# Edge-table counting one-hots shared out over VectorE, GpSimd and ScalarE, and VectorE instructions merged in the edge stage

A Trainium2 kernel in raw Bass, reviewed for correctness before it was run.

## The reference

~~~python
import numpy as np
import jax
import jax.numpy as jnp
def _softmax(x, axis=-1):
    return jax.nn.softmax(x, axis=axis)
def _gelu(x):
    return jax.nn.gelu(x, approximate=True)
def _silu(x):
    return jax.nn.silu(x)
def _sigmoid(x):
    return jax.nn.sigmoid(x)
def _layernorm(x, axis=-1, eps=1e-05):
    m = jnp.mean(x, axis=axis, keepdims=True)
    v = jnp.var(x, axis=axis, keepdims=True)
    return (x - m) / jnp.sqrt(v + eps)
def _scatter_add(tgt, idx, src, axis=0):
    return tgt.at[idx].add(src)
def _segment_sum(src, seg, n):
    return jax.ops.segment_sum(src, seg, n)
kernel_name = 'mk_gnn_preln_d1_gnn_r8_7d2c9c'
def setup_inputs(seed: int=0):
    np.random.seed(seed)
    _w = jnp.asarray
    def _rec_inputs():
        import jax
        import jax.numpy as jnp
        _gk = jax.random.key(seed)
        x = -0.000202 + 1 * jax.random.normal(jax.random.fold_in(_gk, 1), (6250, 128), jnp.float32)
        src = jax.random.randint(jax.random.fold_in(_gk, 2), (100000,), 0, 6250, jnp.int32)
        dst = jnp.minimum((6250 * jax.random.uniform(jax.random.fold_in(_gk, 3), (100000,)) ** 2.0).astype(jnp.int32), 49999)
        _o = jnp.argsort(dst, stable=True)
        src = src[_o]
        dst = dst[_o]
        edge_type_8 = jax.random.randint(jax.random.fold_in(_gk, 12), (100000,), 0, 8, jnp.int32)
        node_type_8 = jax.random.randint(jax.random.fold_in(_gk, 13), (6250,), 0, 8, jnp.int32)
        return (x, src, dst, edge_type_8, node_type_8)
    x, src, dst, edge_type_8, node_type_8 = _rec_inputs()
    def _L0_gnn_setup():
        import jax, jax.numpy as jnp
        import numpy as np
        N = 6250
        E = 50000
        HID = 128
        H = 8
        HS = HID // H
        TN = 8
        R = 8
        L = 2
        OUT = 128
        EPS = 1e-05
        SQRT_D = float(np.sqrt(HS))
        def typed_linear(x, types, W):
            out = jnp.zeros((x.shape[0], W.shape[-1]), x.dtype)
            for t in range(W.shape[0]):
                out = out + jnp.where((types == t)[:, None], x @ W[t], 0.0)
            return out
        def rel_apply(h, etype, W):
            out = jnp.zeros_like(h)
            for r in range(W.shape[1]):
                out = out + jnp.where((etype == r)[:, None, None], jnp.einsum('ehi,hio->eho', h, W[:, r]), 0.0)
            return out
        def gt_layer(x, src, dst, ntype, etype, Wk, Wq, Wv, Wa, pri, Watt, Wmsg, skip, g, b):
            n = x.shape[0]
            k = typed_linear(x, ntype, Wk).reshape(n, H, HS)
            q = typed_linear(x, ntype, Wq).reshape(n, H, HS)
            v = typed_linear(x, ntype, Wv).reshape(n, H, HS)
            k_j, q_i, v_j = (k[src], q[dst], v[src])
            kw = rel_apply(k_j, etype, Watt)
            a = (kw * q_i).sum(-1) * pri[:, etype].T / SQRT_D
            amax = jax.ops.segment_max(a, dst, num_segments=n)
            ex = jnp.exp(a - amax[dst])
            den = jax.ops.segment_sum(ex, dst, num_segments=n)
            alpha = ex / (den[dst] + 1e-16)
            m = rel_apply(v_j, etype, Wmsg)
            agg = jax.ops.segment_sum(alpha[..., None] * m, dst, num_segments=n)
            out = jax.nn.silu(typed_linear(agg.reshape(n, HID), ntype, Wa))
            al = jax.nn.sigmoid(skip[ntype])[:, None]
            out = out * al + x * (1.0 - al)
            mu = out.mean(-1, keepdims=True)
            var = ((out - mu) ** 2).mean(-1, keepdims=True)
            return (out - mu) / jnp.sqrt(var + EPS) * g + b
        key = jax.random.key(seed)
        ks = jax.random.split(key, 12)
        s = 1.0 / np.sqrt(HID)
        sh = 1.0 / np.sqrt(HS)
        return {'x': jax.random.normal(ks[0], (N, HID), jnp.float32), 'edge_index': jax.random.randint(ks[1], (2, E), 0, N, dtype=jnp.int32), 'ntype': jax.random.randint(ks[2], (N,), 0, TN, dtype=jnp.int32), 'etype': jax.random.randint(ks[3], (E,), 0, R, dtype=jnp.int32), 'Wk': jax.random.normal(ks[4], (L, TN, HID, HID), jnp.float32) * s, 'Wq': jax.random.normal(ks[5], (L, TN, HID, HID), jnp.float32) * s, 'Wv': jax.random.normal(ks[6], (L, TN, HID, HID), jnp.float32) * s, 'Wa': jax.random.normal(ks[7], (L, TN, HID, HID), jnp.float32) * s, 'pri': jnp.ones((L, H, R), jnp.float32), 'Watt': jax.random.normal(ks[8], (L, H, R, HS, HS), jnp.float32) * sh, 'Wmsg': jax.random.normal(ks[9], (L, H, R, HS, HS), jnp.float32) * sh, 'skip': jnp.ones((L, TN), jnp.float32), 'ln_g': jnp.ones((L, HID), jnp.float32), 'ln_b': jnp.zeros((L, HID), jnp.float32), 'Wff': jax.random.normal(ks[10], (HID, OUT), jnp.float32) * s, 'bff': jnp.zeros((OUT,), jnp.float32)}
    _L0_gnn_all = _L0_gnn_setup()
    _L0_gnn_in = {k: v for k, v in _L0_gnn_all.items() if k in ('Wk', 'Wq', 'Wv', 'Wa', 'pri', 'Watt', 'Wmsg', 'skip', 'ln_g', 'ln_b', 'Wff', 'bff')}
    del _L0_gnn_all
    return {'x': x, 'src': src, 'dst': dst, 'edge_type_8': edge_type_8, 'node_type_8': node_type_8, 'L0_gnn_Wk': _L0_gnn_in['Wk'], 'L0_gnn_Wq': _L0_gnn_in['Wq'], 'L0_gnn_Wv': _L0_gnn_in['Wv'], 'L0_gnn_Wa': _L0_gnn_in['Wa'], 'L0_gnn_pri': _L0_gnn_in['pri'], 'L0_gnn_Watt': _L0_gnn_in['Watt'], 'L0_gnn_Wmsg': _L0_gnn_in['Wmsg'], 'L0_gnn_skip': _L0_gnn_in['skip'], 'L0_gnn_ln_g': _L0_gnn_in['ln_g'], 'L0_gnn_ln_b': _L0_gnn_in['ln_b'], 'L0_gnn_Wff': _L0_gnn_in['Wff'], 'L0_gnn_bff': _L0_gnn_in['bff']}
def reference(x, src, dst, edge_type_8, node_type_8, L0_gnn_Wk, L0_gnn_Wq, L0_gnn_Wv, L0_gnn_Wa, L0_gnn_pri, L0_gnn_Watt, L0_gnn_Wmsg, L0_gnn_skip, L0_gnn_ln_g, L0_gnn_ln_b, L0_gnn_Wff, L0_gnn_bff):
    import jax
    import jax.numpy as jnp
    def _L0_gnn_ref(x, edge_index, ntype, etype, Wk, Wq, Wv, Wa, pri, Watt, Wmsg, skip, ln_g, ln_b, Wff, bff):
        import jax, jax.numpy as jnp
        import numpy as np
        N = 6250
        E = 50000
        HID = 128
        H = 8
        HS = HID // H
        TN = 8
        R = 8
        L = 2
        OUT = 128
        EPS = 1e-05
        SQRT_D = float(np.sqrt(HS))
        def typed_linear(x, types, W):
            out = jnp.zeros((x.shape[0], W.shape[-1]), x.dtype)
            for t in range(W.shape[0]):
                out = out + jnp.where((types == t)[:, None], x @ W[t], 0.0)
            return out
        def rel_apply(h, etype, W):
            out = jnp.zeros_like(h)
            for r in range(W.shape[1]):
                out = out + jnp.where((etype == r)[:, None, None], jnp.einsum('ehi,hio->eho', h, W[:, r]), 0.0)
            return out
        def gt_layer(x, src, dst, ntype, etype, Wk, Wq, Wv, Wa, pri, Watt, Wmsg, skip, g, b):
            n = x.shape[0]
            k = typed_linear(x, ntype, Wk).reshape(n, H, HS)
            q = typed_linear(x, ntype, Wq).reshape(n, H, HS)
            v = typed_linear(x, ntype, Wv).reshape(n, H, HS)
            k_j, q_i, v_j = (k[src], q[dst], v[src])
            kw = rel_apply(k_j, etype, Watt)
            a = (kw * q_i).sum(-1) * pri[:, etype].T / SQRT_D
            amax = jax.ops.segment_max(a, dst, num_segments=n)
            ex = jnp.exp(a - amax[dst])
            den = jax.ops.segment_sum(ex, dst, num_segments=n)
            alpha = ex / (den[dst] + 1e-16)
            m = rel_apply(v_j, etype, Wmsg)
            agg = jax.ops.segment_sum(alpha[..., None] * m, dst, num_segments=n)
            out = jax.nn.silu(typed_linear(agg.reshape(n, HID), ntype, Wa))
            al = jax.nn.sigmoid(skip[ntype])[:, None]
            out = out * al + x * (1.0 - al)
            mu = out.mean(-1, keepdims=True)
            var = ((out - mu) ** 2).mean(-1, keepdims=True)
            return (out - mu) / jnp.sqrt(var + EPS) * g + b
        src, dst = (edge_index[0], edge_index[1])
        emb = x
        for l in range(L):
            emb = gt_layer(emb, src, dst, ntype, etype, Wk[l], Wq[l], Wv[l], Wa[l], pri[l], Watt[l], Wmsg[l], skip[l], ln_g[l], ln_b[l])
        return emb @ Wff + bff
    edge_index = jnp.stack([src, dst])
    h = jnp.maximum(_layernorm(x, axis=-1), 0.0)
    x = x + _L0_gnn_ref(h, edge_index, node_type_8, edge_type_8, L0_gnn_Wk, L0_gnn_Wq, L0_gnn_Wv, L0_gnn_Wa, L0_gnn_pri, L0_gnn_Watt, L0_gnn_Wmsg, L0_gnn_skip, L0_gnn_ln_g, L0_gnn_ln_b, L0_gnn_Wff, L0_gnn_bff)
    return x
_drawn_inputs = setup_inputs
def setup_inputs(seed=0):
    import zlib
    import numpy as np
    out = dict(_drawn_inputs(seed))
    spreads = {'L0_gnn_pri': (1.0, 0.2),
     'L0_gnn_skip': (1.0, 0.2),
     'L0_gnn_ln_g': (1.0, 0.2),
     'L0_gnn_ln_b': (0.0, 0.1),
     'L0_gnn_bff': (0.0, 0.1)}
    factors = {}
    for name, (base, spread) in spreads.items():
        noise = np.random.default_rng([zlib.crc32(name.encode()), seed]).standard_normal(out[name].shape)
        drawn = base * np.exp(spread * noise) if base else spread * noise
        out[name] = jnp.asarray(drawn.astype(out[name].dtype))
    for name, factor in factors.items():
        out[name] = (out[name] * factor).astype(out[name].dtype)
    return out
~~~

## The kernel before

This version passed the check below.

Parts that the change does not touch are left out, as marked.

~~~python
import concourse.bass as bass
from concourse import mybir
from contextlib import ExitStack
F32 = mybir.dt.float32
BF16 = mybir.dt.bfloat16
I32 = mybir.dt.int32
ALU = mybir.AluOpType
ACT = mybir.ActivationFunctionType
AX = mybir.AxisListType
P = 128
N = 6250
E = 100000
D = 128
H = 8
HS = D // H
TN = 8
R = 8
L = 2
NT = 50
NP = NT * P
G = 14
GH = G * H
B = 56
U = 4
T = B * G
EP = T * P
Q = 112
K7 = T // Q
W = K7 * P
NB = 16
BIG = 1e30
EPS = 1e-5
XW = D + 2
# ... lines 34 to 42 left out
def constants(nc, sb, sem):
# ... lines 44 to 54 left out
    with nc.Block() as block:
        @block.gpsimd
        def _(pool):
            g = nc.gpsimd
            g.memset(c["ones"][:, :], 1.0).then_inc(made, 1)
            g.iota(c["type_iota_i"][:, :], [[1, P]], base=0, channel_multiplier=0).then_inc(made, 1)
            pool.wait_ge(made, 2)
# ... lines 62 to 76 left out
        def _(dve):
# ... lines 78 to 80 left out
            nc.vector.tensor_reduce(c["head_of_row"][:, :],
                                    c["ident"][0:GH, 0:GH].rearrange("p (g h) -> p h g", h=H),
                                    axis=AX.X, op=ALU.add).then_inc(copied, 1)
    return c
def edge_lists(nc, sem, dst, src, etype, edge_dst, edge_key, unsorted):
# ... lines 86 to 89 left out
    with ExitStack() as st:
        sb = lambda n, s, d=F32: st.enter_context(nc.sbuf_tensor(n, s, d))
# ... lines 92 to 94 left out
        ps = st.enter_context(nc.psum_tensor("l_ps", [1, 1], F32))
        with nc.Block() as block:
# ... lines 97 to 110 left out
            def _(dve):
# ... lines 112 to 118 left out
                v.scalar_tensor_tensor(out=srcs[:, :], in0=srcs[:, :], scalar=float(R), in1=rels[:, :],
                                       op0=ALU.mult, op1=ALU.add).then_inc(keyed, 1)
                dve.wait_ge(loaded, 112)
                v.tensor_tensor(falls[:, :], prev[:, :], dsts[:, :], ALU.is_gt).then_inc(counted, 1)
                dve.wait_ge(counted, 1)
                v.reduce_sum(count[:, :], falls[:, :], axis=AX.X).then_inc(counted, 1)
                dve.wait_ge(summed, 1)
                v.tensor_copy(unsorted[:, :], ps[:, :]).then_inc(counted, 1)
            @block.tensor
            def _(pe):
                pe.wait_ge(filled, 5)
                pe.wait_ge(counted, 2)
                nc.tensor.matmul(ps[:, :], count[:, :], one[:, :], start=True, stop=True).then_inc(summed, 1)
def edge_sort(nc, c, sem, edge_dst, edge_key, unsorted, slots):
    s = Signals(sem, "sort")
    C1, C2 = 10, 6
    with ExitStack() as st:
        sb = lambda n, sh, d=F32: st.enter_context(nc.sbuf_tensor(f"s_{n}", sh, d))
# ... lines 137 to 142 left out
        ps = st.enter_context(nc.psum_tensor("s_ps", [P, P], F32))
        ps1 = st.enter_context(nc.psum_tensor("s_ps1", [P, 1], F32))
# ... lines 145 to 150 left out
        with nc.Block() as block:
            @block.sync
            def _(sp):
                with where_unsorted(sp):
                    sp.dma_start(dst[:, :], by_edge(edge_dst[1:EP + 1])).then_inc(s["loaded"], 16)
                    sp.dma_start(key[:, :], by_edge(edge_key)).then_inc(s["loaded"], 16)
                    sp.wait_ge(s["dv"], 1)
                    sp.dma_start(by_node, zero[:, :]).then_inc(s["slots"], 16)
                    sp.wait_ge(s["put"], 16 * T)
                    sp.dma_start(count[:, :], by_node).then_inc(s["loaded"], 16)
                    sp.wait_ge(s["dv"], 4 + T * C1 + 3)
                    sp.dma_start(by_node, run[:, :]).then_inc(s["slots"], 16)
                    sp.wait_ge(s["slots"], 32)
            @block.vector
            def _(dve):
                v = nc.vector
                def chain(at):
                    k = [0]
                    def then(ins, wait=True):
                        k[0] += 1
                        ins.then_inc(s["dv"], 1)
                        if wait:
                            dve.wait_ge(s["dv"], at + k[0])
                    return then
                with where_unsorted(dve):
# ... lines 176 to 202 left out
                    with dve.Fori(0, T) as t:
# ... lines 204 to 211 left out
                        then(v.tensor_scalar(to1[:, :], place[:, :], 1.0, None, ALU.add), wait=False)
                    v.memset(zero[:, :], 0.0).then_inc(s["dv"], 1)
            @block.tensor
            def _(pe):
                with where_unsorted(pe):
                    with pe.Fori(0, T) as t:
                        pe.wait_ge(s["dv"], t * C1 + 7)
                        nc.tensor.matmul(ps[:, :], c["ones"][:, :], diag[:, :], start=True, stop=True).then_inc(s["pe"], 1)
                    pe.wait_ge(s["dv"], 4 + T * C1 + 1)
                    nc.tensor.matmul(ps1[:, :], c["before"][:, :], run[:, NT - 1:NT], start=True, stop=True).then_inc(s["pe"], 1)
            @block.gpsimd
            def _(pool):
# ... lines 224 to 227 left out
                with where_unsorted(pool):
                    pool.wait_ge(s["slots"], 16)
                    ready()
                    with pool.Fori(0, T) as t:
                        pool.wait_ge(s["dv"], t * C1 + 6)
                        ready()
                        g.indirect_dma_start(out=held[:, :], out_offset=None, in_=slots[:, :], in_offset=at(idx)).then_inc(s["got"], 16)
                        pool.wait_ge(s["dv"], t * C1 + (4 + C1))
                        ready()
                        g.indirect_dma_start(out=slots[:, :], out_offset=at(idx), in_=total[:, :], in_offset=None).then_inc(s["put"], 16)
# ... lines 238 to 241 left out
                    with pool.Fori(0, T) as t:
                        pool.wait_ge(s["dv"], t * C2 + (4 + T * C1 + 4))
                        ready()
                        g.indirect_dma_start(out=held[:, :], out_offset=None, in_=slots[:, :], in_offset=at(idx)).then_inc(s["got"], 16)
                        pool.wait_ge(s["dv"], t * C2 + (4 + T * C1 + 3 + C2))
                        ready()
                        g.indirect_dma_start(out=edge_dst.rearrange("(e o) -> e o", o=1), out_offset=at(to1), in_=idx[:, :],
# ... lines 249 to 255 left out
def edge_tables(nc, c, sem, x, ntype, edge_dst, edge_key, tab, scratch):
    s = Signals(sem, "tables")
    with ExitStack() as st:
        sb = lambda n, sh, d=F32: st.enter_context(nc.sbuf_tensor(n, sh, d))
        cur, prev, key, lo_i, hi_i = (sb(f"e_{n}", [Q, W], I32) for n in ("cur", "prev", "key", "lo_i", "hi_i"))
        start, cid, rank, keyf, lo, hi = (sb(f"e_{n}", [Q, W]) for n in ("start", "cid", "rank", "keyf", "lo", "hi"))
        base, w0 = sb("e_base", [Q, 1]), sb("e_w0", [Q, K7])
        w0_i = sb("e_w0_i", [Q, K7], I32)
        new_f, pas_f = sb("e_new", [Q, K7], BF16), sb("e_pas", [Q, K7], BF16)
        lo_t, hi_t = sb("e_lo_t", [P, T], BF16), sb("e_hi_t", [P, T], BF16)
        row_b = sb("e_row_b", [P, P], BF16)
        hot_lo = [sb(f"e_hot_lo{u}", [P, G, P], BF16) for u in range(2)]
        hot_hi = [sb(f"e_hot_hi{u}", [P, G, NT], BF16) for u in range(2)]
        zero_b = sb("e_zero_b", [P, P], BF16)
        has, pre, tot, run, num, cf = (sb(f"e_{n}", [P, NT]) for n in ("has", "pre", "tot", "run", "num", "cf"))
        nt_i, n_i, compact = sb("e_nt_i", [P, NT], I32), sb("e_n_i", [P, NT], I32), sb("e_compact", [P, NT], I32)
        lrb = sb("e_lrb", [GH, B, P])
        xr = sb("e_xr", [P, NT, XW])
        ps_t = [st.enter_context(nc.psum_tensor(f"e_ps_t{u}", [P, K7 + 1, P], F32)) for u in range(2)]
        ps_h = st.enter_context(nc.psum_tensor("e_ps_h", [P, NT], F32))
        ps_s = st.enter_context(nc.psum_tensor("e_ps_s", [P, 256], F32))
        full = N // P
        rest = N - full * P
        HALF = B // 2
        tiles_of = lambda a: a[:, :].rearrange("p (q k) -> p k q", k=K7)
        with nc.Block() as block:
            @block.sync
            def _(sp):
# ... lines 284 to 289 left out
                with nc.allow_non_contiguous_dma(reason="one word for each node, once"):
                    sp.dma_start(nt_i[:, 0:full], ntype[0:full * P].rearrange("(t p) -> p t", p=P)).then_inc(s["nodes_in"], 16)
                    sp.dma_start(nt_i[0:rest, full:full + 1], ntype[full * P:N].rearrange("(p o) -> p o", o=1)).then_inc(s["nodes_in"], 16)
                sp.wait_ge(s["dv"], 12)
                w0_d = scratch["w0"].rearrange("(b s) -> b s", s=NB)
                with nc.allow_non_contiguous_dma(reason="a few words, once"):
# ... lines 296 to 303 left out
                for to, of in ((tab["new"], scratch["new"]), (tab["pass"], scratch["pas"])):
                    sp.dma_start(to[:, :], of.rearrange("(p w) -> p w", p=1).to_broadcast([H, T])).then_inc(s["rows_in"], 16)
                rank_d = scratch["rank"].rearrange("(b g o e) -> g o b e", g=G, e=P, o=1)
                for g in range(G):
                    sp.dma_start(lrb[g * H:(g + 1) * H, :, :], rank_d[g].to_broadcast([H, B, P])).then_inc(s["lrb_in"], 16)
                sp.wait_ge(s["rows_in"], 48)
            @block.vector
            def _(dve):
                v = nc.vector
                n = [0]
                def did(ins):
                    ins.then_inc(s["dv"], 1)
                    n[0] += 1
                def then(ins):
                    did(ins)
                    dve.wait_ge(s["dv"], n[0])
                dve.wait_ge(s["loaded"], 48)
                did(v.tensor_tensor(start[:, :], cur[:, :], prev[:, :], ALU.not_equal))
# ... lines 322 to 340 left out
                dve.wait_ge(s["pe"], 3)
                did(v.tensor_copy(tiles_of(tab["key"]), ps_t[1][:, 0:K7, 0:Q]))
                dve.wait_ge(s["pe"], 4)
                did(v.tensor_copy(tiles_of(lo_t), ps_t[0][:, 0:K7, 0:Q]))
                dve.wait_ge(s["pe"], 5)
                then(v.tensor_copy(tiles_of(hi_t), ps_t[1][:, 0:K7, 0:Q]))
                def hots(b, u, i):
                    if i is not None:
                        dve.wait_ge(s["counted"], b - 1)
                    v.tensor_tensor(hot_lo[u][:, :, :], row_b[:, :].rearrange("p (o e) -> p o e", o=1).to_broadcast([P, G, P]),
                                    lo_t[:, bass.ds(b * G, G)].rearrange("p (g o) -> p g o", o=1).to_broadcast([P, G, P]),
                                    ALU.is_equal).then_inc(s["hot"], 1)
                    v.tensor_tensor(hot_hi[u][:, :, :], row_b[:, 0:NT].rearrange("p (o e) -> p o e", o=1).to_broadcast([P, G, NT]),
                                    hi_t[:, bass.ds(b * G, G)].rearrange("p (g o) -> p g o", o=1).to_broadcast([P, G, NT]),
                                    ALU.is_equal).then_inc(s["hot"], 1)
                hots(0, 0, None)
                hots(1, 1, None)
                with dve.Fori(1, HALF) as i:
                    hots(i * 2, 0, i)
                    hots(i * 2 + 1, 1, i)
                dve.wait_ge(s["counted"], B + 1)
                then(v.tensor_scalar(has[:, :], ps_h[:, :], 1.0, None, ALU.min))
                dve.wait_ge(s["filled"], 4)
                did(v.tensor_copy(num[:, :], n_i[:, :]))
                dve.wait_ge(s["pe"], 6)
                did(v.tensor_copy(pre[:, :], ps_s[:, 64:64 + NT]))
                then(v.tensor_copy(tot[:, :], ps_s[:, 128:128 + NT]))
# ... lines 368 to 383 left out
            def _(pe):
                t = nc.tensor
                pe.wait_ge(s["dv"], 7)
                t.matmul(ps_s[0:Q, 0:1], c["before"][0:Q, 0:Q], cid[:, W - 1:W], start=True, stop=True).then_inc(s["pe"], 1)
                for i, a in enumerate((rank, keyf, lo, hi)):
                    pe.wait_ge(s["dv"], (10, 10, 14, 15)[i])
                    for k in range(K7):
                        last = t.transpose(ps_t[i % 2][:, k, 0:Q], a[:, k * P:(k + 1) * P], c["ident"][0:Q, 0:Q])
                    last.then_inc(s["pe"], 1)
                pe.wait_ge(s["filled"], 3)
                t.matmul(ps_h[:, :], zero_b[:, :], zero_b[:, 0:NT], start=True, stop=False)
                def count(b, u):
                    pe.wait_ge(s["hot"], b * 2 + 2)
                    for g in range(G):
                        last = t.matmul(ps_h[:, :], hot_lo[u][:, g, :], hot_hi[u][:, g, :], start=False, stop=False)
                    last.then_inc(s["counted"], 1)
                with pe.Fori(0, HALF) as i:
                    count(i * 2, 0)
                    count(i * 2 + 1, 1)
                t.matmul(ps_h[:, :], zero_b[:, :], zero_b[:, 0:NT], start=False, stop=True).then_inc(s["counted"], 1)
                pe.wait_ge(s["dv"], 18)
                t.matmul(ps_s[:, 64:64 + NT], c["before"][:, :], has[:, :], start=True, stop=True)
                t.matmul(ps_s[:, 128:128 + NT], c["ones"][:, :], has[:, :], start=True, stop=True).then_inc(s["pe"], 1)
            @block.gpsimd
            def _(pool):
                g = nc.gpsimd
                g.memset(xr[:, :, :], 0.0).then_inc(s["filled"], 1)
                g.memset(nt_i[:, :], 0).then_inc(s["filled"], 1)
                g.memset(zero_b[:, :], 0.0).then_inc(s["filled"], 1)
                g.iota(n_i[:, :], [[P, NT]], base=0, channel_multiplier=1).then_inc(s["filled"], 1)
                pool.wait_ge(s["dv"], 31)
                for i in range(NT):
                    g.indirect_dma_start(out=scratch["rows"][:, :], out_offset=bass.IndirectOffsetOnAxis(ap=compact[:, i:i + 1], axis=0),
                                         in_=xr[:, i, :], in_offset=None).then_inc(s["scattered"], 16)
                pool.wait_ge(s["scattered"], 16 * NT)
def node_stage(nc, c, s, put_out, spent, l, tab, scratch, acc, weights, out):
    q_out, h_out = ([s[f"{x}_out{u}"] for u in range(2)] if l < L else None for x in "qh")
    first, last = l == 0, l == L
    PAIRS = NT // 2
    P2 = 2 * P
    HALF_R = R * 2 * HS
    NORM = 9 if first else 13
    VAR = 5 if first else 8
    TURN = 1 if last else 2
    LIN = TURN + 2
    with ExitStack() as st:
        sb = lambda n, sh, d=F32: st.enter_context(nc.sbuf_tensor(f"n{l}_{n}", sh, d))
        pb = lambda n, sh: st.enter_context(nc.psum_tensor(f"n{l}_{n}", sh, F32))
# ... lines 432 to 488 left out
        with nc.Block() as block:
            @block.vector
            def _(dve):
                v = nc.vector
                n = [0]
                def did(ins):
                    ins.then_inc(s["dv"], 1)
                    n[0] += 1
                def then(ins):
                    did(ins)
                    dve.wait_ge(s["dv"], n[0])
                if not last:
                    v.memset(bd[0][:, :, :], 0.0).then_inc(s["built"], 1)
                    v.memset(bd[1][:, :, :], 0.0).then_inc(s["built"], 1)
                if first:
                    dve.wait_ge(s["rows"], 16)
                    did(v.tensor_copy(type_b[:, :], xr[:, :, D]))
                    did(v.tensor_copy(tab["id"][:, :], xr[:, :, D + 1]))
# ... lines 507 to 514 left out
                if last:
                    dve.wait_ge(s["rows"], 32)
                    dve.wait_ge(s["w"], 96)
                    did(v.tensor_tensor(xr[:, :, 0:D], xr[:, :, 0:D],
                                        bff[:, :].rearrange("p (o d) -> p o d", o=1).to_broadcast([P, NT, D]), ALU.add))
                else:
                    dve.wait_ge(s["bd"], 16 * (3 * H))
                    then(v.tensor_scalar(pri[:, :], pri[:, :], float(HS) ** -0.5, None, ALU.mult))
                    v.tensor_tensor(bd[0][:, :, :], bd[0][:, :, :],
                                    pri[:, :].rearrange("p (r o) -> p r o", o=1).to_broadcast([P, R, 2 * HS]),
                                    ALU.mult).then_inc(s["built"], 1)
                dve.wait_ge(s["dv"], n[0])
                def masks(to, of, p, signal):
                    for k in range(TN):
# ... lines 529 to 531 left out
                def aggregate(p):
# ... lines 533 to 537 left out
                    dve.wait_ge(s["agg"], p * 3 + 2)
                    v.tensor_tensor(agg[:, :], agg[:, :], acc[:, 0, cols(p)], ALU.mult).then_inc(s["agg"], 1)
                    if early(p, 1):
                        dve.wait_ge(s["type_row"], 16)
# ... lines 542 to 552 left out
                def variance(p, u):
                    then = normed(p, [0])
                    if not first:
                        hp = pair(h, p)
                        if early(p, 1):
                            dve.wait_ge(s["rows"], 32 if last else 16)
                        dve.wait_ge(s["silu"], p + 1)
                        s_ = act_out[u][:, :, :]
# ... lines 561 to 565 left out
                    for j in range(2):
                        then(v.bn_stats(stats[:, j, :], of[:, bass.ds(p * 2 + j, 1), 0:D].rearrange("p o d -> p (o d)")), wait=j == 1)
                    dve.sem_inc(s["bn"], 1)
                    for j in range(2):
                        then(v.bn_aggr(mean_var[:, j, :], stats[:, j, :]), wait=j == 1)
                    then(v.tensor_scalar(var[:, :], mean_var[:, :, 1], EPS, None, ALU.add), wait=False)
                def normalise(p, u, stores):
# ... lines 573 to 580 left out
                    for j in range(2):
                        then(v.tensor_scalar(final[u][:, j, :], of[:, bass.ds(p * 2 + j, 1), 0:D].rearrange("p o d -> p (o d)"),
                                             mean_var[:, j, 0:1], rstd[:, j:j + 1], ALU.subtract, ALU.mult), wait=j == 1)
                    f = final[u][:, :, :]
                    if first:
                        then(v.tensor_scalar(f, f, 0.0, None, ALU.max), wait=False)
                    else:
                        for a, op in ((gain, ALU.mult), (shift, ALU.add)):
                            then(v.tensor_tensor(f, f, a[:, :].rearrange("p (o d) -> p o d", o=1).to_broadcast([P, 2, D]), op), wait=a is gain)
                def rows_out(p, j):
                    dve.wait_ge(s["rel"], p * 2 + j + 1)
# ... lines 592 to 810 left out
            def _(pool):
                g = nc.gpsimd
                if first:
                    pool.wait_ge(s["dv"], 2)
                def put(i, u, peeled=False):
                    t = i * 2 + u
                    if not peeled:
                        pool.wait_ge(put_out[u], i * 16)
                    g.tensor_copy(ids[u][:, :], tab["id"][:, bass.ds(t, 1)]).then_inc(s["id"], 1)
                    pool.wait_ge(s["id"], t + 1)
                    pool.wait_ge(s["y" if last else "rel_a"], t + 1)
# ... lines 822 to 838 left out
def edge_stage(nc, c, s, rows_in, spent, l, tab, scratch, acc):
    q_in = [s[f"q_in{u}"] for u in range(2)]
    TP = G // 2
    EARLY = 8
    FOUR = 4
    NF = -(-G // FOUR)
    fours = [range(FOUR * k, min(G, FOUR * (k + 1))) for k in range(NF)]
    with ExitStack() as st:
        sb = lambda n, sh, d=F32: st.enter_context(nc.sbuf_tensor(f"g{l}_{n}", sh, d))
        pb = lambda n, sh: st.enter_context(nc.psum_tensor(f"g{l}_{n}", sh, F32))
# ... lines 849 to 885 left out
        with nc.Block() as block:
            @block.sync
            def _(sp):
                spent.clear(sp)
                regs = [sp.alloc_register(f"sp_window{l}_{k}") for k in range(4)]
                def batch(i, j, b):
                    u = j % 2
                    if not early(b, 2):
                        sp.wait_ge(s["spread"], (b - 1) * NF)
                    for g in range(G):
                        w = windows(sp, regs, b, g)
                        sp.dma_start(qw[u][:, g, :], scratch["q"][bass.ds(w, P), :]).then_inc(q_in[u], 16)
                over(sp, batch, None)
            @block.gpsimd
            def _(pool):
                g_ = nc.gpsimd
                def batch(i, j, b):
                    if not early(b, U):
                        pool.wait_ge(s["sums"], (b - U + 1) * TP)
                    g_.tensor_copy(ids[j][:, :], tab["key"][:, bass.ds(b * G, G)]).then_inc(s["ids"], 1)
                    pool.wait_ge(s["ids"], b + 1)
                    pool.sem_inc(s["go"], 1)
                    for g in range(G):
                        g_.indirect_dma_start(out=rows[j][:, g, :], out_offset=None, in_=scratch["kv"][:, :],
                                              in_offset=bass.IndirectOffsetOnAxis(ap=ids[j][:, g:g + 1], axis=0)).then_inc(rows_in[2 * j + (g >= EARLY)], 16)
                    if isinstance(b, int) and b == 0:
                        g_.memset(acc[:, :, :], 0.0).then_inc(s["zeroed"], 1)
# ... lines 913 to 916 left out
            def _(dve):
                v = nc.vector
                regs = [dve.alloc_register(f"dve_window{l}_{k}") for k in range(4)]
                def one_hot(b, j):
                    if not early(b, U):
                        dve.wait_ge(s["sums"], (b - U + 1) * TP)
                    v.tensor_tensor(hot[j][:, :, :], c["row"][:, :].rearrange("p (o e) -> p o e", o=1).to_broadcast([P, G, P]),
                                    tab["rank"][:, bass.ds(b * G, G)].rearrange("p (g o) -> p g o", o=1).to_broadcast([P, G, P]),
                                    ALU.is_equal).then_inc(s["hot"], 1)
                def columns(b, j, some):
                    dve.wait_ge(s["copied"], b * G + some[-1] + 1)
                    for g in some:
# ... lines 929 to 932 left out
                        v.scalar_tensor_tensor(out=at, in0=at, scalar=scale[j % 2][:, g:g + 1], in1=firsts[j % 2][:, g, :].rearrange("p (a o) -> p a o", o=1),
                                               op0=ALU.mult, op1=ALU.add).then_inc(s["column"], 1)
                def products(i, j, b, some):
                    for k in some:
                        four = fours[k]
                        if k == 0:
                            dve.wait_ge(rows_in[2 * j], (i + 1) * 16 * EARLY)
                        if k * FOUR == EARLY:
                            dve.wait_ge(rows_in[2 * j + 1], (i + 1) * 16 * (G - EARLY))
                        part = rows[j][:, four[0]:four[-1] + 1, 0:D]
                        dve.wait_ge(s["spread"], b * NF + k + 1)
                        v.tensor_tensor(part, part, ps_q[k % 2][:, 0:len(four), :], ALU.mult).then_inc(s["prod"], 1)
                def scores(j, b):
                    for k in range(2):
                        dve.wait_ge(s["prod"], b * NF + (k + 1) * NF // 2)
                        v.reduce_sum(score[:, k * TP:(k + 1) * TP, :],
                                     rows[j][:, k * TP:(k + 1) * TP, 0:D].rearrange("p g (h d) -> p g h d", h=H),
                                     axis=AX.X).then_inc(s["score"], 1)
                def own_maxima(b):
                    dve.wait_ge(s["score_t"], b + 1)
                    dve.wait_ge(s["seam"], b + 1)
                    v.tensor_tensor_scan(fwd[:, :], seam[:, 0:P], score_t, -BIG, ALU.add, ALU.max).then_inc(s["chain"], 1)
                    dve.wait_ge(s["chain"], b * CHAIN + 1)
                    v.tensor_tensor_scan(top[:, ::-1], seam[:, 1:P + 1][:, ::-1], fwd[:, ::-1], -BIG, ALU.add, ALU.max).then_inc(s["chain"], 1)
                    dve.wait_ge(s["chain"], b * CHAIN + 2)
                    v.tensor_scalar(ends[:, 0, :], c["tile_mask"][:, :], top[:, 0:1], None, ALU.mult).then_inc(s["ends"], 1)
                    v.tensor_scalar(ends[:, 1, :], c["tile_mask"][:, :], top[:, P - 1:P], None, ALU.mult).then_inc(s["ends"], 1)
                def carried(b, j):
                    if early(b, 1):
                        dve.wait_ge(s["zeroed"], 3)
                    dve.wait_ge(s["ends_ps"], b + 1)
                    ca, cb = carry[j % 2], carry[1 - j % 2]
                    v.tensor_copy(ca[:, 0:1], cb[:, G:G + 1]).then_inc(s["chain"], 1)
                    v.tensor_tensor_scan(ca[:, 1:G + 1], tab["pass"][:, bass.ds(b * G, G)], ends_ps[:, G:2 * G],
                                         cb[:, G:G + 1], ALU.add, ALU.max).then_inc(s["chain"], 1)
                    dve.wait_ge(s["chain"], b * CHAIN + 4)
                    v.tensor_tensor(into[:, :], ca[:, 0:G], tab["new"][:, bass.ds(b * G, G)], ALU.add).then_inc(s["chain"], 1)
                    dve.wait_ge(s["chain"], b * CHAIN + 5)
                    v.tensor_tensor(top1[:, :], into[:, :], ends_ps[:, 0:G], ALU.max).then_inc(s["chain"], 1)
                    v.tensor_tensor(into_x[:, :, :], into[:, :].rearrange("p (g o) -> p g o", o=1).to_broadcast([H, G, H]),
                                    c["ident"][0:H, 0:H].rearrange("p (o h) -> p o h", o=1).to_broadcast([H, G, H]),
                                    ALU.mult).then_inc(s["carry"], 1)
                    dve.wait_ge(s["chain"], b * CHAIN + 6)
                    v.tensor_tensor(delta[:, :], into[:, :], top1[:, :], ALU.subtract).then_inc(s["scale"], 1)
                def shift(b):
                    dve.wait_ge(s["carry_ps"], b + 1)
                    v.tensor_tensor_scan(m[:, :], seam[:, 0:P], top[:, :], into_ps, ALU.add, ALU.max).then_inc(s["chain"], 1)
                    dve.wait_ge(s["chain"], b * CHAIN + 7)
                    v.tensor_tensor(shifted[:, :], score_t, m[:, :], ALU.subtract).then_inc(s["shifted"], 1)
                def messages(b, j):
                    dve.wait_ge(s["exp_sb"], b + 1)
                    for k in range(2):
                        half = rows[j][:, k * TP:(k + 1) * TP, :]
                        v.tensor_tensor(half[:, :, D:2 * D], half[:, :, D:2 * D], half[:, :, 0:D], ALU.mult).then_inc(s["message"], 1)
                def step(i, j, b):
                    new, mid, old = in_flight(i, j, b)
                    if mid:
                        own_maxima(mid[0])
                    if new:
                        products(i, j, b, [0])
                    if mid:
                        carried(*mid)
                    if new and in_flight(i, j + 1, b + 1)[0]:
                        one_hot(b + 1, (j + 1) % U)
                    if mid:
                        shift(mid[0])
# ... lines 999 to 1020 left out
            def _(act):
                a = nc.scalar
                regs = [act.alloc_register(f"act_window{l}_{k}") for k in range(4)]
                def copies(b, j, some):
                    for g in some:
                        w = windows(act, regs, b, g)
                        ps = ps_sum[(j * TP + g // 2) % 2]
                        if g % 2 == 0:
                            act.wait_ge(s["sums"], b * TP + g // 2 + 1)
                            a.activation(firsts[j % 2][:, g:g + 2, :].rearrange("p g (a o) -> p g a o", o=1),
                                         ps[:, :, :, 0:1], ACT.Copy)
# ... lines 1032 to 1037 left out
                def turned(b, some):
                    for k in some:
                        four = fours[k]
                        act.wait_ge(s["turned_ps"], b * NF + k + 1)
                        a.activation(hot_t[:, four[0]:four[-1] + 1, :], ps_hot[k % 2][:, 0:len(four), :], ACT.Copy).then_inc(s["turned"], 1)
                def flags(b):
# ... lines 1044 to 1047 left out
                def step(i, j, b):
# ... lines 1049 to 1053 left out
                    if mid:
                        act.wait_ge(s["scale"], mid[0] + 1)
                        a.activation(grown[:, :], delta[:, :], ACT.Exp).then_inc(s["scale_sb"], 1)
                    if new:
# ... lines 1058 to 1060 left out
                    if mid:
                        act.wait_ge(s["scale_ps"], mid[0] + 1)
                        a.activation(scale[mid[1] % 2][:, :], scale_ps, ACT.Copy).then_inc(s["scale_sb"], 1)
                        act.wait_ge(s["shifted"], mid[0] + 1)
                        a.activation(exp_t[:, :], shifted[:, :], ACT.Exp).then_inc(s["exp_t"], 1)
                    if old:
                        copies(*old, range(8, 10))
                    if mid:
                        act.wait_ge(s["exp_ps"], mid[0] + 1)
                        a.activation(rows[mid[1]][:, :, 0:D].rearrange("p g (h d) -> p g h d", h=H),
                                     exp_ps.rearrange("p (g h o) -> p g h o", h=H, o=1).to_broadcast([P, G, H, HS]), ACT.Copy).then_inc(s["exp_sb"], 1)
                    if old:
                        copies(*old, range(10, G))
                    if new:
                        flags(b)
                def end():
                    for n in range(2):
                        step(B // U, n, B + n)
                over(act, step, end)
            @block.tensor
            def _(pe):
                t = nc.tensor
                def sums(b, j, some):
                    for g in some:
                        if g == 0:
                            pe.wait_ge(s["message"], b * 2 + 1)
                        if g == TP:
                            pe.wait_ge(s["message"], b * 2 + 2)
                        if g % 2 == 0 and not (early(b, 1) and g < 4):
                            pe.wait_ge(s["copied"], b * G + g - 2)
                        ps = ps_sum[(j * TP + g // 2) % 2]
                        t.matmul(ps[:, g % 2, 0, :], rows[j][:, g, D:2 * D], hot[j][:, g, :], start=True, stop=True)
                        ins = t.matmul(ps[:, g % 2, 1, :], rows[j][:, g, 0:D], hot[j][:, g, :], start=True, stop=True)
                        if g % 2:
                            ins.then_inc(s["sums"], 1)
                def turn(b, j, some):
                    for k in some:
                        if k == 0:
                            pe.wait_ge(s["hot"], b + 1)
                        if not (early(b, 1) and k < 2):
                            pe.wait_ge(s["turned"], b * NF + k - 1)
                        for n, g in enumerate(fours[k]):
                            ins = t.transpose(ps_hot[k % 2][:, n, :], hot[j][:, g, :], c["ident"][:, :])
                        ins.then_inc(s["turned_ps"], 1)
                def spread(i, j, b, some):
                    for k in some:
                        if k == 0:
                            pe.wait_ge(q_in[j % 2], (i * 2 + j // 2 + 1) * 16 * G)
                        pe.wait_ge(s["turned"], b * NF + k + 1)
                        if not (early(b, 1) and k < 2):
                            pe.wait_ge(s["prod"], b * NF + k - 1)
                        for n, g in enumerate(fours[k]):
                            ins = t.matmul(ps_q[k % 2][:, n, :], hot_t[:, g, :], qw[j % 2][:, g, :], start=True, stop=True)
                        ins.then_inc(s["spread"], 1)
                def step(i, j, b):
                    new, mid, old = in_flight(i, j, b)
                    if new:
                        turn(b, j, [0, 1])
                    if mid:
                        pe.wait_ge(s["score"], mid[0] * 2 + 2)
                        t.transpose(score_t, score[:, :, :].rearrange("p g h -> p (g h)"), c["ident"][:, :]).then_inc(s["score_t"], 1)
                    if new:
                        spread(i, j, b, [0])
                        turn(b, j, [2])
                    if old:
                        sums(*old, range(0, 4))
                    if mid:
                        pe.wait_ge(s["ends"], mid[0] * 2 + 2)
                        t.matmul(ends_ps, c["head_of_row"][:, :], ends[:, :, :].rearrange("p a g -> p (a g)"), start=True, stop=True).then_inc(s["ends_ps"], 1)
                    if new:
                        turn(b, j, [3])
                        spread(i, j, b, [1])
                    if old:
                        sums(*old, range(4, 8))
                    if mid:
                        pe.wait_ge(s["carry"], mid[0] + 1)
                        t.matmul(into_ps, into_x[:, :, :].rearrange("p g h -> p (g h)"), c["ones"][0:H, 0:1], start=True, stop=True).then_inc(s["carry_ps"], 1)
                        pe.wait_ge(s["scale_sb"], mid[0] * 2 + 1)
                        t.matmul(scale_ps, c["head_of_feature"][:, :], grown[:, :], start=True, stop=True).then_inc(s["scale_ps"], 1)
                    if new:
# ... lines 1141 to 1145 left out
                    if mid:
                        pe.wait_ge(s["exp_t"], mid[0] + 1)
                        t.transpose(exp_ps, exp_t[:, :], c["ident"][0:GH, 0:GH]).then_inc(s["exp_ps"], 1)
                    if old:
                        sums(*old, range(10, G))
# ... lines 1151 to 1154 left out
CHAIN = 7
def gnn(nc: bass.Bass, x, src, dst, edge_type_8, node_type_8, Wk, Wq, Wv, Wa, pri, Watt, Wmsg, skip, ln_g, ln_b,
# ... lines 1157 to 1159 left out
    dram = lambda n, sh, d=F32: nc.dram_tensor(n, sh, d, kind="Internal").ap()
# ... lines 1161 to 1164 left out
    with ExitStack() as st:
        sb = lambda n, s, d=F32: st.enter_context(nc.sbuf_tensor(n, s, d))
        sem = lambda n: st.enter_context(nc.semaphore(n))
# ... lines 1168 to 1184 left out
_INS = ["x", "src", "dst", "edge_type_8", "node_type_8"] + ["L0_gnn_" + n for n in (
    "Wk", "Wq", "Wv", "Wa", "pri", "Watt", "Wmsg", "skip", "ln_g", "ln_b", "Wff", "bff")]
def kernel(**inputs):
# ... lines 1188 to 1192 left out
    for name in _INS:
        a = _np.ascontiguousarray(inputs[name])
        arrays[f"in_{name}"] = a
        args.append(nc.dram_tensor(f"in_{name}", a.shape, mybir.dt.from_np(a.dtype), kind="ExternalInput").ap())
    out = nc.dram_tensor("out_nodes", (N, D), F32, kind="ExternalOutput").ap()
# ... lines 1198 to 1201 left out
~~~

## The change

The change takes work off VectorE. In `edge_tables`, the one-hot of each edge's high node digit is no longer a VectorE compare: GpSimd subtracts the digit from a row of indices, and ScalarE squares the difference and takes `Relu(1 - d^2)`, while VectorE keeps the low digit. In `edge_stage`, three pairs of VectorE instructions (score reduction, first and last run maxima, message products) become one instruction each. The semaphore thresholds on TensorE are rewritten to match.

~~~diff
--- before.py
+++ after.py
@@ -265,8 +265,9 @@
         lo_t, hi_t = sb("e_lo_t", [P, T], BF16), sb("e_hi_t", [P, T], BF16)
         row_b = sb("e_row_b", [P, P], BF16)
         hot_lo = [sb(f"e_hot_lo{u}", [P, G, P], BF16) for u in range(2)]
         hot_hi = [sb(f"e_hot_hi{u}", [P, G, NT], BF16) for u in range(2)]
+        off_hi = [sb(f"e_off_hi{u}", [P, G, NT], BF16) for u in range(2)]
         zero_b = sb("e_zero_b", [P, P], BF16)
         has, pre, tot, run, num, cf = (sb(f"e_{n}", [P, NT]) for n in ("has", "pre", "tot", "run", "num", "cf"))
         nt_i, n_i, compact = sb("e_nt_i", [P, NT], I32), sb("e_n_i", [P, NT], I32), sb("e_compact", [P, NT], I32)
         lrb = sb("e_lrb", [GH, B, P])
@@ -349,11 +350,8 @@
                         dve.wait_ge(s["counted"], b - 1)
                     v.tensor_tensor(hot_lo[u][:, :, :], row_b[:, :].rearrange("p (o e) -> p o e", o=1).to_broadcast([P, G, P]),
                                     lo_t[:, bass.ds(b * G, G)].rearrange("p (g o) -> p g o", o=1).to_broadcast([P, G, P]),
                                     ALU.is_equal).then_inc(s["hot"], 1)
-                    v.tensor_tensor(hot_hi[u][:, :, :], row_b[:, 0:NT].rearrange("p (o e) -> p o e", o=1).to_broadcast([P, G, NT]),
-                                    hi_t[:, bass.ds(b * G, G)].rearrange("p (g o) -> p g o", o=1).to_broadcast([P, G, NT]),
-                                    ALU.is_equal).then_inc(s["hot"], 1)
                 hots(0, 0, None)
                 hots(1, 1, None)
                 with dve.Fori(1, HALF) as i:
                     hots(i * 2, 0, i)
@@ -392,9 +390,10 @@
                     last.then_inc(s["pe"], 1)
                 pe.wait_ge(s["filled"], 3)
                 t.matmul(ps_h[:, :], zero_b[:, :], zero_b[:, 0:NT], start=True, stop=False)
                 def count(b, u):
-                    pe.wait_ge(s["hot"], b * 2 + 2)
+                    pe.wait_ge(s["hot"], b + 1)
+                    pe.wait_ge(s["hot_hi"], b + 1)
                     for g in range(G):
                         last = t.matmul(ps_h[:, :], hot_lo[u][:, g, :], hot_hi[u][:, g, :], start=False, stop=False)
                     last.then_inc(s["counted"], 1)
                 with pe.Fori(0, HALF) as i:
@@ -403,15 +402,42 @@
                 t.matmul(ps_h[:, :], zero_b[:, :], zero_b[:, 0:NT], start=False, stop=True).then_inc(s["counted"], 1)
                 pe.wait_ge(s["dv"], 18)
                 t.matmul(ps_s[:, 64:64 + NT], c["before"][:, :], has[:, :], start=True, stop=True)
                 t.matmul(ps_s[:, 128:128 + NT], c["ones"][:, :], has[:, :], start=True, stop=True).then_inc(s["pe"], 1)
+            @block.scalar
+            def _(act):
+                def hots(b, u, i):
+                    act.wait_ge(s["off_hi"], b + 1)
+                    off = off_hi[u][:, :, :]
+                    nc.scalar.activation(off, off, ACT.Square).then_inc(s["squared"], 1)
+                    if i is not None:
+                        act.wait_ge(s["counted"], b - 1)
+                    act.wait_ge(s["squared"], b + 1)
+                    nc.scalar.activation(hot_hi[u][:, :, :], off, ACT.Relu, bias=c["ones"][:, 0:1], scale=-1.0).then_inc(s["hot_hi"], 1)
+                hots(0, 0, None)
+                hots(1, 1, None)
+                with act.Fori(1, HALF) as i:
+                    hots(i * 2, 0, i)
+                    hots(i * 2 + 1, 1, i)
             @block.gpsimd
             def _(pool):
                 g = nc.gpsimd
                 g.memset(xr[:, :, :], 0.0).then_inc(s["filled"], 1)
                 g.memset(nt_i[:, :], 0).then_inc(s["filled"], 1)
                 g.memset(zero_b[:, :], 0.0).then_inc(s["filled"], 1)
                 g.iota(n_i[:, :], [[P, NT]], base=0, channel_multiplier=1).then_inc(s["filled"], 1)
+                pool.wait_ge(s["dv"], 17)
+                def offsets(b, u, i):
+                    if i is not None:
+                        pool.wait_ge(s["hot_hi"], b - 1)
+                    g.tensor_tensor(off_hi[u][:, :, :], row_b[:, 0:NT].rearrange("p (o e) -> p o e", o=1).to_broadcast([P, G, NT]),
+                                    hi_t[:, bass.ds(b * G, G)].rearrange("p (g o) -> p g o", o=1).to_broadcast([P, G, NT]),
+                                    ALU.subtract).then_inc(s["off_hi"], 1)
+                offsets(0, 0, None)
+                offsets(1, 1, None)
+                with pool.Fori(1, HALF) as i:
+                    offsets(i * 2, 0, i)
+                    offsets(i * 2 + 1, 1, i)
                 pool.wait_ge(s["dv"], 31)
                 for i in range(NT):
                     g.indirect_dma_start(out=scratch["rows"][:, :], out_offset=bass.IndirectOffsetOnAxis(ap=compact[:, i:i + 1], axis=0),
                                          in_=xr[:, i, :], in_offset=None).then_inc(s["scattered"], 16)
@@ -942,22 +968,21 @@
                         part = rows[j][:, four[0]:four[-1] + 1, 0:D]
                         dve.wait_ge(s["spread"], b * NF + k + 1)
                         v.tensor_tensor(part, part, ps_q[k % 2][:, 0:len(four), :], ALU.mult).then_inc(s["prod"], 1)
                 def scores(j, b):
-                    for k in range(2):
-                        dve.wait_ge(s["prod"], b * NF + (k + 1) * NF // 2)
-                        v.reduce_sum(score[:, k * TP:(k + 1) * TP, :],
-                                     rows[j][:, k * TP:(k + 1) * TP, 0:D].rearrange("p g (h d) -> p g h d", h=H),
-                                     axis=AX.X).then_inc(s["score"], 1)
+                    dve.wait_ge(s["prod"], b * NF + NF)
+                    v.reduce_sum(score[:, :, :], rows[j][:, :, 0:D].rearrange("p g (h d) -> p g h d", h=H),
+                                 axis=AX.X).then_inc(s["score"], 1)
                 def own_maxima(b):
                     dve.wait_ge(s["score_t"], b + 1)
                     dve.wait_ge(s["seam"], b + 1)
                     v.tensor_tensor_scan(fwd[:, :], seam[:, 0:P], score_t, -BIG, ALU.add, ALU.max).then_inc(s["chain"], 1)
                     dve.wait_ge(s["chain"], b * CHAIN + 1)
                     v.tensor_tensor_scan(top[:, ::-1], seam[:, 1:P + 1][:, ::-1], fwd[:, ::-1], -BIG, ALU.add, ALU.max).then_inc(s["chain"], 1)
                     dve.wait_ge(s["chain"], b * CHAIN + 2)
-                    v.tensor_scalar(ends[:, 0, :], c["tile_mask"][:, :], top[:, 0:1], None, ALU.mult).then_inc(s["ends"], 1)
-                    v.tensor_scalar(ends[:, 1, :], c["tile_mask"][:, :], top[:, P - 1:P], None, ALU.mult).then_inc(s["ends"], 1)
+                    v.tensor_tensor(ends[:, :, :], c["tile_mask"][:, :].rearrange("p (o g) -> p o g", o=1).to_broadcast([GH, 2, G]),
+                                    top[:, 0:P:P - 1].rearrange("p (a o) -> p a o", o=1).to_broadcast([GH, 2, G]),
+                                    ALU.mult).then_inc(s["ends"], 1)
                 def carried(b, j):
                     if early(b, 1):
                         dve.wait_ge(s["zeroed"], 3)
                     dve.wait_ge(s["ends_ps"], b + 1)
@@ -980,11 +1005,9 @@
                     dve.wait_ge(s["chain"], b * CHAIN + 7)
                     v.tensor_tensor(shifted[:, :], score_t, m[:, :], ALU.subtract).then_inc(s["shifted"], 1)
                 def messages(b, j):
                     dve.wait_ge(s["exp_sb"], b + 1)
-                    for k in range(2):
-                        half = rows[j][:, k * TP:(k + 1) * TP, :]
-                        v.tensor_tensor(half[:, :, D:2 * D], half[:, :, D:2 * D], half[:, :, 0:D], ALU.mult).then_inc(s["message"], 1)
+                    v.tensor_tensor(rows[j][:, :, D:2 * D], rows[j][:, :, D:2 * D], rows[j][:, :, 0:D], ALU.mult).then_inc(s["message"], 1)
                 def step(i, j, b):
                     new, mid, old = in_flight(i, j, b)
                     if mid:
                         own_maxima(mid[0])
@@ -1082,11 +1105,9 @@
                 t = nc.tensor
                 def sums(b, j, some):
                     for g in some:
                         if g == 0:
-                            pe.wait_ge(s["message"], b * 2 + 1)
-                        if g == TP:
-                            pe.wait_ge(s["message"], b * 2 + 2)
+                            pe.wait_ge(s["message"], b + 1)
                         if g % 2 == 0 and not (early(b, 1) and g < 4):
                             pe.wait_ge(s["copied"], b * G + g - 2)
                         ps = ps_sum[(j * TP + g // 2) % 2]
                         t.matmul(ps[:, g % 2, 0, :], rows[j][:, g, D:2 * D], hot[j][:, g, :], start=True, stop=True)
@@ -1116,17 +1137,17 @@
                     new, mid, old = in_flight(i, j, b)
                     if new:
                         turn(b, j, [0, 1])
                     if mid:
-                        pe.wait_ge(s["score"], mid[0] * 2 + 2)
+                        pe.wait_ge(s["score"], mid[0] + 1)
                         t.transpose(score_t, score[:, :, :].rearrange("p g h -> p (g h)"), c["ident"][:, :]).then_inc(s["score_t"], 1)
                     if new:
                         spread(i, j, b, [0])
                         turn(b, j, [2])
                     if old:
                         sums(*old, range(0, 4))
                     if mid:
-                        pe.wait_ge(s["ends"], mid[0] * 2 + 2)
+                        pe.wait_ge(s["ends"], mid[0] + 1)
                         t.matmul(ends_ps, c["head_of_row"][:, :], ends[:, :, :].rearrange("p a g -> p (a g)"), start=True, stop=True).then_inc(s["ends_ps"], 1)
                     if new:
                         turn(b, j, [3])
                         spread(i, j, b, [1])
~~~

## The check

The check is the build for the chip, then a run in the instruction-level simulator with its race detector on. The run must end, and the outputs must be finite and agree with the reference within bounds. The ways it can end:

A. it passes
B. a data race: two accesses to the same memory (SBUF, PSUM or DRAM) that nothing orders, a PSUM bank conflict among them
C. a semaphore race: a wait that different increments can meet, or an increment or clear that is not ordered with a wait and can change what the wait sees
D. deadlock or hang: instructions wait on each other for ever, whether the build finds the cycle, the simulator stops, or the run times out
E. NaN or inf turns up in an output or on the way
F. wrong values: finite, but they differ from the reference by more than the check allows
G. a read of memory that was never written or still holds another tile's data, or an access out of bounds
H. the build refuses the kernel: no space, an operand or instruction that the hardware rules do not allow, or a check of the builder such as low-precision accumulation
I. the chip stops the program with an error

## The review, before the run

**Inputs of the new GpSimd stage.** Pool reads `row_b` and `hi_t` after `pool.wait_ge(s["dv"], 17)`. TensorE's unchanged wait for 18 guards `has`, and `hots` never touches `dv`. The preceding `then(...)`, the copy into `hi_t`, is therefore increment 17. VectorE itself read `row_b` behind that same point, so `row_b` is ordered too. The four `filled` increments are issued before this wait, so TensorE (`filled` 3) and VectorE (`filled` 4) cannot be starved.

**`off_hi[u]`.** There are two buffers and 56 batches.
- Pool writes batch b, and ScalarE waits `off_hi >= b + 1`.
- Square runs in place and raises `squared`. `act.wait_ge(s["squared"], b + 1)` orders the Relu's read after it on the same engine.
- Pool rewrites the buffer at b after `hot_hi >= b - 1`, which means the Relu of b-2 is done. At b=2 this needs 1, which ScalarE gives without further help from Pool.

**`hot_hi[u]`.** The Relu of b waits `counted >= b - 1`, so TensorE has finished batch b-2. TensorE waits `hot_hi >= b + 1`. WAR, RAW and WAW are all covered.

**`hot_lo[u]`.** `hot` now rises once per batch and TensorE waits `b + 1`. VectorE's reuse wait on `counted` is unchanged. The last trip is b=55: TensorE needs 56 on both semaphores, and each producer gives 2 + 27*2 = 56. The closing zero matmul brings `counted` to 57, which is `B + 1`.

**Cycle check.** Pool waits on ScalarE at b-2, ScalarE on Pool at b and on TensorE at b-2, and TensorE on both producers at b. Every back edge is two batches old, so there is no deadlock. Each new semaphore has one incrementing engine, so no wait can be met by a stranger.

**Numerics of the one-hot.**
- Index values up to 127 and their differences are exact in bf16.
- d=0 gives 1, |d|=1 gives 0, and a larger d gives a negative number clipped to 0. Rounding of large squares does not matter.
- The sign of the subtraction vanishes in the square.
- The bias `c["ones"][:, 0:1]` is a per-partition column set in an earlier block. The Trainium skill's "ScalarE: Activation LUTs" page gives `func(scale * in + bias)`, so `scale=-1.0` yields 1-d².

**Legality.** Pool touches only SBUF here. The operands have two free dimensions, all starting at partition 0. Dynamic `bass.ds` on Pool is already used in `edge_stage`. The extra SBUF is 2 × 1400 bytes per partition.

**Scores.** NF = 4. The old second half already waited `b*NF + 4` within the same call, so the single wait adds no dependency. The output is [128,14,8] from [128,14,8,16]. TensorE's `score` wait becomes `mid[0] + 1`. VectorE overwrites `score` only after `own_maxima` has waited on `score_t`.

**Messages.** There is one increment per batch, and TensorE waits `b + 1` at g=0, which now covers all 14 tiles. Dropping the g=TP wait is therefore right. The row buffer is refilled only after `sums`.

**Ends.** `top[:, 0:P:P-1]` has step 127 over 128, so it takes elements 0 and 127. With `o=1` and the broadcast this becomes [112,2,14], matching `tile_mask` broadcast over the middle dimension. The layout is the same as `ends[:, 0, :]` and `ends[:, 1, :]` before. It sits behind `chain` b*7+2, and the number of `chain` increments is still 7. TensorE waits `mid[0] + 1`. VectorE rewrites `ends` only after the previous `ends_ps` wait in `carried`.

**Least trusted place.** The stepped slice `0:P:P-1` is least trusted, because its length does not divide evenly: a floor count would give one element and silently broadcast it. Under ordinary slicing rules the count is two, and `top[:, ::-1]` shows stepped slices are supported. After that comes the chance that an unshown line waits on an old `score`, `ends` or `message` count. All visible uses were updated, and the natural consumers are the ones shown.

A 0.88, B 0.03, C 0.01, D 0.02, E 0.01, F 0.02, G 0.01, H 0.02, I 0.00

Forecast: A

## The result

The version passed the check.

## Which parts matter

Each of these was run through the same check:

- the change without its part at lines 407 to 414 (from `@block.gpsimd`) of the kernel before: deadlocked ("DeadlockException: Deadlock detected! / simulate(): machine quiescent with 33 timeline(s) still parked — deadlock: /   core 0 I-17131: parked on SemWait { wait: SyncWait { sync_type: semaphore, id: 124, ant_name: Some("tables_counted"), wait_mode: sem_ge_reg, wait_value: None, wait_reg: Some("DVE_tmp_488") }, receive_overhead_ns: 11 }")
- the change without its part at lines 946 to 959 (from `for k in range(2):`) of the kernel before: failed with a data race ("RaceCondition: Single-core race (core 0) / READ(g0_score) without proper synchronization with prior op WRITE(g0_score) which is DVE instruction #642, but this READ is only synchronized with DVE instructions through #641. / Prior Instruction I-3459 : DVE TensorReduce wait:S[edges_prod]>=4 out=[dt.float32@g0_score_set+56:[[112, 128], [1, 56]]] in=[dt.float32@g0_rows0_set+1792:[[3584, 128], [256, 7], [16, 8], [1, 16]]] op=AluOpType.add axis=AxisListType.X  update:S[edges_score]++1")
- the change without its part at lines 984 to 1088 (from `for k in range(2):`) of the kernel before: passed the check

## Why

**The one-hot pipeline in `edge_tables`.** Three engines now feed TensorE through double buffers.
- Pool rewrites `off_hi[u]` for batch b after `pool.wait_ge(s["hot_hi"], b - 1)`. A count of b-1 means the Relu of batch b-2, the last reader of that buffer, has finished.
- ScalarE waits `off_hi >= b + 1`, squares in place, then waits on its own result with `act.wait_ge(s["squared"], b + 1)`.
- It writes `hot_hi[u]` only after `counted >= b - 1`, so TensorE is done with batch b-2.
- TensorE waits `hot >= b + 1` and `hot_hi >= b + 1`. Each producer makes 2 + 27*2 = 56 increments, which is what the last batch, b=55, needs.

**The run without the part at lines 407 to 414.** In code order, `count` in TensorE waits on `hot`, then on `hot_hi`, and increments `counted` after its matmuls. VectorE waits on `counted` inside `hots` before it rewrites `hot_lo`. With the ScalarE and Pool loops gone, nothing raises `hot_hi`. TensorE never reaches its increment, and VectorE waits for TensorE. The tool shows that end: `tables_counted` with a register threshold, which fits the `Fori` wait and not the constant `B + 1`.

**The start of Pool's loop.** `pool.wait_ge(s["dv"], 17)` must come after the copy into `hi_t` and before `has`. `has` is computed after `counted >= B + 1`, which now depends on Pool. A threshold of 18 would close a cycle: Pool on `has`, VectorE on TensorE, TensorE on ScalarE, ScalarE on Pool. A threshold of 16 would not cover the copy into `hi_t`. Neither was run. The pass supports 17 as the right number.

**Numerics of the one-hot.** Only three cases matter: d=0 gives 1, |d|=1 gives 0, and larger |d| gives a negative number that Relu clips. Small integer differences are exact in bf16, and rounding a large square cannot bring it down to 1. A linear `1 - d` without the square would have marked negative differences; that was not run.

**Merged scores and ends.** One increment per batch replaces two, and TensorE's waits become `mid[0] + 1`. The run that kept the old producers with the new waits decides this. With two increments per batch, the wait of batch 0 is met after the first half, and from batch 1 on the 2b increments of the earlier batches already meet it. The tool names the second-half write, `g0_score_set+56` with `S[edges_prod]>=4`. That offset is 7 tiles times 8 heads, and 4 is what the old formula gives at b=0, k=1. The transpose's read of those columns is then not ordered after their write. The old `ends` pair has the same mismatch, but the tool stopped at `score`, so that half is not shown on its own.

**Merged messages.** This part holds both the producer and the two TensorE waits. Without it the kernel also passes, so the old pair and the new single form are each consistent, and the rest of the change does not depend on it. With one increment after all 14 tiles, the wait at `g == 0` covers the tiles from `TP` on. Merging the producer while keeping `b * 2 + 2` would have asked for more increments than exist; not run.

**The stepped slice.** `top[:, 0:P:P - 1]` names elements 0 and 127, so the broadcast gives [GH, 2, G] in the old order of `ends`.

**Not settled.** No run isolates the slice, the `squared` wait, the in-place Square or the `counted` guard on ScalarE. The values in `ends` reach the outputs through `carried`, `delta` and `scale`, which rescales partial sums, but the check compares final outputs and does not look at `ends` itself.

## On a chip

The pass does not show that the split saves time. By the Trainium skill's "SBUF — State Buffer" page, a VectorE instruction with two SBUF inputs contends with a GpSimd instruction that reads SBUF. The low-digit compare on VectorE and the subtract on Pool are such a pair, so they may block each other; nothing shown measures it.

## The review in hindsight

The forecast was right. The deciding steps were the counts: "each producer gives 2 + 27*2 = 56" with every back edge two batches old, and the pairing of each merged instruction with its rewritten threshold, as in "TensorE's `score` wait becomes `mid[0] + 1`". Two of the three ablations bear on the pairing of producers and waits. Removing the new producers starves `count`, and restoring the two-increment producers under the new waits gives a race on `g0_score`.

One step was looser than it sounded. "The preceding `then(...)`, the copy into `hi_t`, is therefore increment 17" is inferred from TensorE's wait for 18 guarding `has`. That wait alone bounds `has` from above, since a smaller number for `has` would also satisfy it. The review did not note that a smaller number would have made Pool's wait a deadlock. The result supports 17.

## What to carry to other kernels

When several incrementing instructions are merged into one, change every threshold on that semaphore in the same edit: the run with old producers and new waits shows a too-low threshold turning into a race on the half that the wait does not cover. When a producer moves to another engine, follow the chain from its first wait to the last consumer, because a missing stage can show up as a deadlock reported at another engine, here VectorE waiting on `counted`. Count the increments over the peeled batches and all loop trips against the last wait.
